# A change to a kernel

A Trainium2 kernel in raw Bass. Each change is traced through the code before it is run; then its result is given, and at the end why.

## The inputs

From the reference program:

~~~python
kernel_name = 'mk_gnn_ffn_d2_gnn_r8_2711c7'
~~~

The reference program's inputs, by name, type and shape:

~~~text
x: float32 [12500, 256]
src: int32 [212500]
dst: int32 [212500]
L0_gnn_W: float32 [256, 256]
L0_gnn_att_src: float32 [4, 64]
L0_gnn_att_dst: float32 [4, 64]
L0_gnn_bias: float32 [256]
L0_ffn_Wr: float32 [256, 8]
L0_ffn_br: float32 [8]
L0_ffn_W1: float32 [8, 256, 256]
L0_ffn_b1: float32 [8, 256]
L0_ffn_g1: float32 [8, 256]
L0_ffn_be1: float32 [8, 256]
L0_ffn_m1: float32 [8, 256]
L0_ffn_v1: float32 [8, 256]
L0_ffn_W2: float32 [8, 256, 256]
L0_ffn_b2: float32 [8, 256]
L0_ffn_g2: float32 [8, 256]
L0_ffn_be2: float32 [8, 256]
L0_ffn_m2: float32 [8, 256]
L0_ffn_v2: float32 [8, 256]
L0_ffn_Wo: float32 [8, 256, 256]
L0_ffn_bo: float32 [8, 256]
L1_gnn_W: float32 [256, 256]
L1_gnn_att_src: float32 [8, 32]
L1_gnn_att_dst: float32 [8, 32]
L1_gnn_bias: float32 [256]
L1_gnn_gamma: float32 [256]
L1_gnn_beta: float32 [256]
L1_ffn_W_gat: float32 [256, 16]
L1_ffn_att_src: float32 [4, 4]
L1_ffn_att_dst: float32 [4, 4]
L1_ffn_b_gat: float32 [16]
L1_ffn_ln_gamma: float32 [16]
L1_ffn_ln_beta: float32 [16]
L1_ffn_W1: float32 [4, 256, 512]
L1_ffn_b1: float32 [4, 512]
L1_ffn_W2: float32 [4, 512, 256]
L1_ffn_b2: float32 [4, 256]
L1_ffn_edge_index: int32 [2, 131072]
~~~

## The kernel

This version passes the check below. Parts that the changes do not touch are left out, as marked.

~~~python
from contextlib import ExitStack
import concourse.bass as bass
from concourse import mybir
ALU = mybir.AluOpType
ACT = mybir.ActivationFunctionType
AX = mybir.AxisListType
F32 = mybir.dt.float32
I32 = mybir.dt.int32
P = 128
NODES, DIM = 12500, 256
NB = -(-NODES // P)
CHUNK = 4
# ... lines 13 to 31 left out
class Ctx:
# ... lines 33 to 45 left out
    def ps(self, name, shape, dt=F32):
        return self.stack.enter_context(self.nc.psum_tensor(f"{self.stage}_{name}", list(shape), dt))
# ... lines 48 to 60 left out
def make_constants(nc, c):
    K = {
        "ident": c.sb("ident", [P, P]), "ones": c.sb("ones", [P, P]),
# ... lines 64 to 67 left out
    with nc.Block() as block:
        @block.gpsimd
        def _(pool):
            nc.gpsimd.memset(K["ident"][:, :], 0.0).then_inc(filled, 1)
            nc.gpsimd.memset(K["ones"][:, :], 1.0).then_inc(filled, 1)
# ... lines 73 to 77 left out
            nc.gpsimd.affine_select(out=K["ident"][:, :], in_=K["ident"][:, :], compare_op=ALU.not_equal, fill=1.0,
# ... lines 79 to 84 left out
def sort_keys(nc, K, name, src, dst, keys, tag, own, tables):
# ... lines 86 to 98 left out
    with Ctx(nc, name) as c:
# ... lines 100 to 102 left out
        across = [c.ps(f"across{q}", [P, 4, P]) for q in range(Q)]
# ... lines 104 to 115 left out
        with nc.Block() as block:
# ... lines 117 to 211 left out
            def _(pe):
                for j in range(1, PB + 1):
                    for there, at in ((0, place_of(LB, j)), (j, (place_of(LB, j) + 1 + j) % 2)):
                        pe.wait_ge(stepped, 2 * (ahead(j) + there))
                        for q in range(Q):
                            for h in range(4):
                                mm = nc.tensor.transpose(across[q][:, h, :],
                                                         keys[at][:, (4 * q + h) * P:(4 * q + h + 1) * P],
                                                         K["ident"][:, :])
# ... lines 221 to 226 left out
class FirstTables:
    SLOTS, LOT, STORES = 7, 8, 4
    def __init__(self, nc, K, name, xin, ws, table, ready):
        self.nc, self.K, self.name, self.ws, self.ready = nc, K, name, ws, ready
# ... lines 231 to 235 left out
    def place(self, c):
# ... lines 237 to 244 left out
        self.xTp = [c.ps(f"xTp{h}", [P, KC, 2, P]) for h in range(2)]
        self.hp = [c.ps(f"hp{j}", [P, 512]) for j in range(2)]
# ... lines 247 to 334 left out
    def multiply(self, pe, slot):
        nc, pairs = self.nc, self.pairs[slot]
        def turn(n):
# ... lines 338 to 340 left out
            for k in range(KC):
                for j in range(2):
                    mm = nc.tensor.transpose(self.xTp[n % 2][:, k, j, :], self.xn[n % self.LOT][:, j, k * P:(k + 1) * P],
                                             self.K["ident"][:, :])
# ... lines 345 to 360 left out
class RouterOrder:
    SLOTS, LOCAL, SEP, PIECES = 6, 4, 32, 7
    def __init__(self, nc, K, c, name, src, dst, sorted_keys, seps, firsts, start, count):
        self.nc, self.K, self.src, self.dst, self.start, self.count = nc, K, src, dst, start, count
# ... lines 365 to 426 left out
    def turn(self, pe, banks, count):
        pe.wait_ge(self.turn_ready, count)
        for q, bank in enumerate(banks):
            for h in range(4):
                mm = self.nc.tensor.transpose(bank[:, h, :], self.keys[0][:, (4 * q + h) * P:(4 * q + h + 1) * P],
                                              self.K["ident"][:, :])
            mm.then_inc(self.turned, 1)
    def vector(self, dve, banks):
        nc, K, keys, M = self.nc, self.K, self.keys, self.M
# ... lines 436 to 576 left out
class EdgeSums:
    G, LAG = 42, 1
    def __init__(self, nc, K, c, cols, H, F, table, sorted_keys, start, count, nodes, made, fill, rsum, endi, has):
        self.nc, self.K, self.cols, self.H, self.table = nc, K, cols, H, table
# ... lines 581 to 605 left out
        spare = every[:, cols * X - 2 * (cols + 1):]
        self.dst, self.dstf = spare[:, 0:cols + 1].bitcast(I32), spare[:, cols + 1:2 * (cols + 1)]
        self.lone, self.run = spare[:, 0:cols], spare[:, cols + 1:2 * cols + 1]
# ... lines 609 to 620 left out
        dst, dstf, inner, before = self.dst, self.dstf, self.lone, self.run
# ... lines 622 to 653 left out
        nc, G = self.nc, self.G
# ... lines 655 to 685 left out
        nc, H, W, X = self.nc, self.H, self.W, self.X
# ... lines 687 to 714 left out
        nc, H, W, D = self.nc, self.H, self.W, self.D
# ... lines 716 to 730 left out
    def finish(self):
        nc, K, H, W, D, X, NG = self.nc, self.K, self.H, self.W, self.D, self.X, self.NG
        col, n = self.span(NG)
        with Ctx(nc, "rf") as c:
            turned = c.ps("turned", [P, 3, P])
            backp = c.ps("backp", [P, 2, W])
# ... lines 737 to 746 left out
            with nc.Block() as block:
# ... lines 748 to 758 left out
                def _(pe):
                    pe.wait_ge(spread, 1)
                    for q, t in enumerate((self.edge[:, 0:W], wide[:, 0, :], wide[:, 1, :])):
                        mm = nc.tensor.transpose(turned[0:W, q, :], t, K["ident"][:, :])
                    mm.then_inc(rows_turned, 1)
                    pe.wait_ge(state_ready, 1)
                    for q, t in enumerate((total, high)):
                        mm = nc.tensor.transpose(backp[:, q, :], t[0:W, 0:P], K["ident"][0:W, 0:W])
# ... lines 767 to 779 left out
                def _(dve):
# ... lines 781 to 808 left out
                    link(copy(wide[:, 1, :], backp[:, 1, :]))
# ... lines 810 to 815 left out
                    link(tt(join[:, 1, :], join[:, 1, :], backp[:, 0, :], ALU.mult))
# ... lines 817 to 819 left out
def edge_layout(nc, K, name, keys, cols, lay, lasts, arena):
    KB = cols // P
    assert keys.shape[1] == cols and KB % 4 == 0
    with Ctx(nc, name) as c:
        node, nodef = c.sb("node", [P, cols], I32), c.sb("nodef", [P, cols + 2])
        spare = lambda q: arena[:, q * (cols + 1):q * (cols + 1) + cols]
        work, away = spare(0).bitcast(I32), spare(1).bitcast(I32)
        srcf, low, pads, step = (spare(q) for q in range(2, 6))
# ... lines 828 to 832 left out
        before = c.sb("before", [P, 1])
# ... lines 834 to 837 left out
        turnp = [c.ps(f"turnp{j}", [P, 4, P]) for j in range(4)]
        besidep, tallyp, countp = (c.ps(n, [P, 2, P]) for n in ("besidep", "tallyp", "countp"))
# ... lines 840 to 848 left out
        here, there, after = nodef[:, 1:cols + 1], nodef[:, 0:cols], nodef[:, 2:cols + 2]
        with nc.Block() as block:
# ... lines 851 to 883 left out
            def _(pe):
                def turn(g):
# ... lines 886 to 888 left out
                    for j in range(4):
                        mm = nc.tensor.transpose(turnp[g % 4][:, j, :], fields[f][:, k + j, :], K["ident"][:, :])
# ... lines 891 to 908 left out
                nc.tensor.matmul(countp[:, 1, 0:NB], K["ones"][:, :], tally[:, :], start=True, stop=True)\
                    .then_inc(counted, 1)
            @block.vector
            def _(dve):
# ... lines 913 to 923 left out
                link(copy(beside[:, 1:P + 1], K["ident"][:, :]))
# ... lines 925 to 930 left out
                dve.wait_ge(src_done, 1)
                link(ts(work, node[:, :], P - 1, None, ALU.bitwise_and))
                dve.sem_inc(low_ready, 1)
                link(ts(pads, here, float(NB * P), -4.0 * P, ALU.is_ge, ALU.mult))
                dve.wait_ge(low_done, 1)
                link(stt(out=low, in0=low, scalar=-1.0, in1=pads, op0=ALU.mult, op1=ALU.add))
                dve.sem_inc(mark_ready, 1)
                dve.wait_ge(beside_in, 1)
                link(copy(nodef[:, 0:1], besidep[:, 0, 0:1]))
                link(copy(nodef[:, cols + 1:cols + 2], besidep[:, 0, 1:2]))
                link(nc.vector.memset(nodef[0:1, 0:1], -1.0))
                link(tt(ends[:, :, 0, :], tiled(here), tiled(there), ALU.not_equal))
                link(tt(ends[:, :, 1, :], tiled(here), tiled(after), ALU.not_equal))
                link(nc.vector.tensor_reduce(cont[:, :, :], ends[:, :, :, :], AX.X, ALU.max))
                link(ts(cont[:, :, :], cont[:, :, :], LOW, None, ALU.mult))
                dve.sem_inc(cont_ready, 1)
                for g in range(len(groups) // 2):
                    take(g)
                link(ts(headi[:, 0, :], tiled(node[:, :])[:, :, 0], P - 1, None, ALU.bitwise_and))
                link(ts(headi[:, 1, :], tiled(node[:, :])[:, :, 0], 7, None, ALU.arith_shift_right))
                link(copy(headf[:, :, :], headi[:, :, :]))
                dve.wait_ge(turned, len(groups) // 2)
                for q, t in enumerate((srcf, pads)):
                    link(tt(tiled(t), K["iota"][:, :].unsqueeze(1).to_broadcast([P, KB, P]),
                            headf[:, q, :].unsqueeze(2).to_broadcast([P, KB, P]), ALU.is_equal))
                dve.sem_inc(head_ready, 1)
                dve.wait_ge(numbered, 2)
                link(copy(before[:, :], minus[:, :]))
                link(ts(upto[:, :], K["iota"][:, :], before[:, 0:1], None, ALU.is_gt))
                for g in range(len(groups) // 2, len(groups)):
                    take(g)
                dve.wait_ge(tallied, 1)
                link(copy(tally[:, :], tallyp[:, 0, 0:NB]))
                dve.sem_inc(tally_ready, 1)
                dve.wait_ge(reach_in, 16)
                link(ts(away, reach[:, 0:cols], -1.0, before[:, 0:1], ALU.mult, ALU.add))
                link(ts(away, away, P - 1, None, ALU.bitwise_and))
                link(tt(step, reach[:, 1:cols + 1], reach[:, 0:cols], ALU.subtract))
                link(tt(side[:, :, 1], away, step, ALU.is_ge))
                dve.sem_inc(mark_ready, 1)
                dve.wait_ge(counted, 1)
                link(nc.vector.tensor_tensor_scan(tile[:, :], K["ones"][:, 0:NB], countp[:, 1, 0:NB], -1.0, ALU.mult,
                                                  ALU.add))
                link(tt(tile[:, :], tile[:, :], countp[:, 1, 0:NB], ALU.subtract))
                link(tt(tile[:, :], tile[:, :], countp[:, 0, 0:NB], ALU.add))
                link(copy(tilei[:, :], tile[:, :]))
                link(ts(rank[:, :], tilei[:, :], LOT - 1, None, ALU.bitwise_and))
                link(ts(tilei[:, :], tilei[:, :], 2, 9, ALU.arith_shift_right, ALU.logical_shift_left))
                link(tt(rank[:, :], rank[:, :], tilei[:, :], ALU.bitwise_or))
                assert LOT == 4 and P == 128
                link(tt(lasts, rank[:, :], quadi[:, 0:1].to_broadcast([P, NB]), ALU.bitwise_or))
def sum_messages(nc, K, name, tiles, H, table, lay, sums, room, beside):
    W, R, D, G, T = DIM + H, DIM + 2 * H, DIM // H, H // 4, SPAN
    N = tiles // T
    LOTS, LEAD, BANKS, RING = T // LOT, 3, 4, 4
    HEAD = T // 2
    STEPS = 19
    WC, AC = slice(DIM, DIM + H), slice(DIM, DIM + 2 * H)
    HELD = 4
    assert tiles % T == 0 and N % 2 == 1 and H % 4 == 0 and T % BANKS == 0 and LOTS % RING == 0 and LOTS % HELD == 0
    with Ctx(nc, name) as c:
        slot = [room[:, a * T * R:(a + 1) * T * R].rearrange("p (t r) -> p t r", r=R) for a in range(2)]
        now = room[:, 2 * T * R:2 * T * R + HELD * LOT * W].rearrange("p (s w) -> p s w", w=W)
        carried = c.sb("carried", [P, W])
        src = [c.sb(f"src{a}", [P, T], I32) for a in range(2)]
        side = [c.sb(f"side{a}", [P, T, 2]) for a in range(2)]
        mark, keep = ([side[a][:, :, q] for a in range(2)] for q in range(2))
        ends = [c.sb(f"ends{a}", [P, 2, P]) for a in range(2)]
        fm, lm = ([ends[a][:, q, :] for a in range(2)] for q in range(2))
        both_cont = [c.sb(f"cont{a}", [P, T, 2]) for a in range(2)]
        cont = [both_cont[a][:, :, :].rearrange("p t q -> p q t") for a in range(2)]
        to = [c.sb(f"to{q}", [P, LOT, P]) for q in range(RING)]
        inn, innt = c.sb("inn", [P, P]), c.sb("innt", [P, T])
        fill, fwd, ad, bwd = (c.sb(n, [P, G, P]) for n in ("fill", "fwd", "ad", "bwd"))
        score, low = c.sb("score", [P, 2, G, P]), c.sb("low", [P, G, P])
        tails, cin = c.sb("tails", [P, 2, G, T]), c.sb("cin", [P, 2, G, T])
        over = c.sb("over", [P, 2, G, T + 1])
        heads, cinb = c.sb("heads", [P, G, T]), c.sb("cinb", [P, G, T])
        passb = c.sb("passb", [P, G, T + 1])
        fixc = c.sb("fixc", [P, G])
# ... lines 1011 to 1017 stand in the diff
             "a_turned", "d_turned", "f_turned", "weighed", "exp_ready", "fix_exp", "fix_ready", "fixed", "corrected",
             "msg_ready", "cleared", "scanned", "picked", "absolute", "to_ready", "summed", "added", "passed"))
        held = [c.sem(f"held{s}") for s in range(HELD)]
        METAS = 1 + P // T + 1
        with nc.Block() as block:
            @block.sync
            def _(sp):
                def load_src(a, k):
                    sp.dma_start(src[a][:, :], lay["srcs"][:, bass.ds(k * T, T)]).then_inc(src_in[a], 16)
                def load_meta(a, k):
                    sp.dma_start(side[a][:, :, :], lay["side"][:, bass.ds(k * T, T), :]).then_inc(meta_in[a], 16)
                    for q in range(P // T):
                        sp.dma_start(ends[a][q * T:(q + 1) * T, :, :].rearrange("t q e -> t (q e)"),
                                     lay["ends"][bass.ds(k * (2 * T * P), 2 * T * P)].rearrange("(t e) -> t e", e=2 * P))\
                          .then_inc(meta_in[a], 16)
                    sp.dma_start(both_cont[a][:, :, :].rearrange("p t q -> p (t q)"),
                                 lay["cont"][bass.ds(k * (2 * T), 2 * T)].partition_broadcast(P))\
                      .then_inc(meta_in[a], 16)
                def again(a, k, turn):
                    sp.wait_ge(landed[a], turn * (16 * T) + 16 * T)
                    load_src(a, k)
                    if k > 2:
                        keep_lots(k - 3, range(LOTS // 2, LOTS))
                        load_meta(1 - a, k - 1)
                    keep_lots(k - 2, range(LOTS // 2))
                def keep_lots(k, lots):
                    for q in lots:
                        sp.wait_ge(added, k * T + (q + 1) * LOT + BANKS)
                        s = q % HELD
                        sp.dma_start(sums[bass.ds((k * LOTS + q) * P, P), :],
                                     now[:, s * LOT:(s + 1) * LOT, :].rearrange("p u w -> p (u w)"))\
                          .then_inc(held[s], 16)
                for a in range(2):
                    load_src(a, a)
                    load_meta(a, a)
                if beside is not None:
                    beside(sp)
                again(0, 2, 0)
                for i in range(N // 2 - 1):
                    again(1, i * 2 + 3, i)
                    again(0, i * 2 + 4, i + 1)
                keep_lots(N - 3, range(LOTS // 2, LOTS))
                load_meta(0, N - 1)
                for k in (N - 2, N - 1):
                    keep_lots(k, range(LOTS))
                for s in range(HELD):
                    sp.wait_ge(held[s], N * LOTS // HELD * 16)
            @block.gpsimd
            def _(pool):
                def gather(a, u):
                    nc.gpsimd.indirect_dma_start(
                        slot[a][:, u, :], None, table,
                        bass.IndirectOffsetOnAxis(ap=src[a][:, u:u + 1], axis=0)).then_inc(landed[a], 16)
                def again(i, r):
                    pool.wait_ge(src_in[r], i * 16 + 32)
                    for q in range(LOTS):
                        pool.wait_ge(summed, i * (2 * T) + r * T + (q + 1) * LOT + RING * LOT)
                        pool.sem_inc(passed, 1)
                        for u in range(LOT):
                            gather(r, q * LOT + u)
                for a in range(2):
                    pool.wait_ge(src_in[a], 16)
                    pool.sem_inc(passed, 1)
                    for u in range(T):
                        gather(a, u)
                for i in range(N // 2 - 1):
                    for r in range(2):
                        again(i, r)
                again(N // 2 - 1, 0)
            @block.scalar
            def _(act):
                def rows_to(a, k, q, turn):
                    act.wait_ge(meta_in[a], turn * (16 * METAS) + 16 * METAS)
                    act.wait_ge(summed, k * T + (q + 1) * LOT)
                    s = q % RING
                    for u in range(LOT):
                        ab = nc.scalar.activation(to[s][:, u, :], K["iota"][:, :], ACT.Abs,
                                                  bias=mark[a][:, q * LOT + u:q * LOT + u + 1])
                    ab.then_inc(absolute, 1)
                    act.wait_ge(absolute, k * LOTS + q + 1)
                    nc.scalar.activation(to[s][:, :, :], to[s][:, :, :], ACT.Relu, bias=K["ones"][:, 0:1], scale=-1.0)\
                      .then_inc(to_ready, 1)
                def weights(a, k):
                    act.wait_ge(d_turned, k + 1)
                    nc.scalar.activation(slot[a][:, :, WC], backp[:, 0:G * P].rearrange("p (h t) -> p t h", t=T),
                                         ACT.Exp).then_inc(exp_ready, 1)
                    act.wait_ge(f_turned, k + 1)
                    nc.scalar.activation(fix[0:1, :], firstp[0:1, 0:G * P].rearrange("p (h t) -> p h t", t=T)[:, :, 0],
                                         ACT.Exp).then_inc(fix_exp, 1)
                def pick(a, k, turn):
                    act.wait_ge(landed[a], turn * (16 * T) + 16 * T)
                    act.wait_ge(weighed, k * STEPS)
                    nc.scalar.copy(asrc[:, :, :], slot[a][:, :, AC].rearrange("p t h -> p h t")).then_inc(picked, 1)
                def early(a, k, turn):
                    rows_to(a, k, 0, turn)
                    weights(a, k)
                    for q in range(1, LOTS // 2 + 1):
                        rows_to(a, k, q, turn)
                def late(a, k, turn):
                    for q in range(LOTS // 2 + 1, LOTS):
                        rows_to(a, k, q, turn)
                act.sem_inc(summed, RING * LOT)
                pick(0, 0, 0)
                early(0, 0, 0)
                for i in range(N // 2 - 1):
                    pick(1, i * 2 + 1, i)
                    late(0, i * 2, i)
                    early(1, i * 2 + 1, i)
                    pick(0, i * 2 + 2, i + 1)
                    late(1, i * 2 + 1, i)
                    early(0, i * 2 + 2, i + 1)
                pick(1, N - 2, N // 2 - 1)
                late(0, N - 3, N // 2 - 1)
                early(1, N - 2, N // 2 - 1)
                late(1, N - 2, N // 2 - 1)
                pick(0, N - 1, N // 2)
                early(0, N - 1, N // 2)
                late(0, N - 1, N // 2)
            @block.tensor
            def _(pe):
                def turn_in(k):
                    pe.wait_ge(picked, k + 1)
                    for g in range(2 * G):
                        mm = nc.tensor.transpose(inp[:, g * P:(g + 1) * P],
                                                 asrc[:, 4 * g:4 * g + 4, :].rearrange("p h t -> p (h t)"),
                                                 K["ident"][:, :])
                    mm.then_inc(a_turned, 1)
                def turn_back(k):
                    pe.wait_ge(weighed, k * STEPS + 17)
                    for g in range(G):
                        mm = nc.tensor.transpose(backp[:, g * P:(g + 1) * P], low[:, g, :], K["ident"][:, :])
                    mm.then_inc(d_turned, 1)
                    pe.wait_ge(weighed, k * STEPS + 19)
                    for g in range(G):
                        mm = nc.tensor.transpose(firstp[0:1, g * P:(g + 1) * P], fixc[:, g:g + 1], K["ident"][:, :])
                    mm.then_inc(f_turned, 1)
                def correct(k):
                    pe.wait_ge(to_ready, k * LOTS + 1)
                    pe.wait_ge(fix_ready, k + 1)
                    nc.tensor.matmul(fixp[:, 0:H], to[0][0:1, 0, :], fix[0:1, :], start=True, stop=True)\
                      .then_inc(fixed, 1)
# ... lines 1159 to 1164 stand in the diff
                def early(a, k):
                    for u in range(HEAD):
                        add_up(a, k, u)
                        if u == 1:
                            correct(k)
                def both(b, a, k):
                    turn_in(k)
                    for u in range(HEAD, T):
                        if u == HEAD + 15:
                            turn_back(k)
                        add_up(b, k - 1, u)
                    early(a, k)
                turn_in(0)
                turn_back(0)
                early(0, 0)
                for i in range(N // 2 - 1):
                    both(0, 1, i * 2 + 1)
                    both(1, 0, i * 2 + 2)
                both(0, 1, N - 2)
                for u in range(HEAD, T):
                    add_up(1, N - 2, u)
                turn_in(N - 1)
                turn_back(N - 1)
                early(0, N - 1)
                for u in range(HEAD, T):
                    add_up(0, N - 1, u)
            @block.vector
            def _(dve):
                tt, stt, ts = nc.vector.tensor_tensor, nc.vector.scalar_tensor_tensor, nc.vector.tensor_scalar
                scan, turn32 = nc.vector.tensor_tensor_scan, nc.vector.transpose
                back = lambda x: x[:, ::-1]
                wide = lambda x: x.rearrange("p q g e -> p (q g e)")
                def weigh(s, a, k, turn):
                    done = lambda n: dve.wait_ge(weighed, k * STEPS + n)
                    halved = lambda n: dve.wait_ge(scanned, k * 5 + n)
                    if s == 0:
                        dve.wait_ge(meta_in[a], turn * (16 * METAS) + 16 * METAS)
                        nc.vector.tensor_copy(over[:, :, :, 0:1], over[:, :, :, T:T + 1]).then_inc(weighed, 1)
                        ts(innt[:, :], cont[a][:, 0, :], 0.0, None, ALU.is_equal).then_inc(weighed, 1)
                        ts(inn[:, :], fm[a], 0.0, None, ALU.is_equal).then_inc(weighed, 1)
                        dve.wait_ge(a_turned, k + 1)
                        for g in range(G):
                            m = stt(out=fill[:, g, :], in0=fm[a], scalar=0.0, in1=inp[:, (G + g) * P:(G + g + 1) * P],
                                    op0=ALU.is_lt, op1=ALU.mult)
                        m.then_inc(weighed, 1)
                    elif s == 1:
                        for g in range(G):
                            m = scan(fwd[:, g, :], fm[a], inp[:, g * P:(g + 1) * P], LOW, ALU.add, ALU.max)
                        m.then_inc(weighed, 1)
                        done(4)
                        for g in range(G):
                            m = scan(ad[:, g, :], inn[:, :], fill[:, g, :], 0.0, ALU.mult, ALU.add)
                        m.then_inc(weighed, 1)
                    elif s == 2:
                        done(6)
                        for q, x in enumerate((fwd, ad)):
                            for g in range(G):
                                m = turn32(tails[:, q, g, :], x[:, g, P - T:P])
                        m.then_inc(weighed, 1)
                    elif s == 3:
                        done(7)
                        for g in range(G):
                            m = scan(over[:, 0, g, 1:T + 1], cont[a][:, 0, :], tails[:, 0, g, :], over[:, 0, g, 0:1],
                                     ALU.add, ALU.max)
                        for g in range(G):
                            m = scan(over[:, 1, g, 1:T + 1], innt[:, :], tails[:, 1, g, :], over[:, 1, g, 0:1],
                                     ALU.mult, ALU.add)
                        m.then_inc(weighed, 1)
                    elif s == 4:
                        done(8)
                        for q in range(2):
                            for g in range(G):
                                m = turn32(cin[:, q, g, :], over[:, q, g, 0:T])
                        m.then_inc(weighed, 1)
                    elif s == 5:
                        done(9)
                        for g in range(G):
                            m = scan(fwd[:, g, :], fm[a], fwd[:, g, :], cin[:, 0, g, T - 1:T], ALU.add, ALU.max)
                        m.then_inc(scanned, 1)
                        for g in range(G):
                            m = scan(ad[:, g, :], inn[:, :], fill[:, g, :], cin[:, 1, g, T - 1:T], ALU.mult, ALU.add)
                        m.then_inc(weighed, 1)
                    elif s == 6:
# ... lines 1248 to 1252 left out
                        tt(score[:, 0, :, :], inp[:, 0:G * P].rearrange("p (g e) -> p g e", e=P), ad[:, :, :], ALU.add)\
# ... lines 1254 to 1303 left out
                def add(a, k, u, alone=False):
# ... lines 1305 to 1307 left out
                    if u == 0:
                        dve.wait_ge(fixed, k + 1)
                        for cs, w in ((slice(0, DIM), D), (WC, 1)):
                            m = stt(out=carried[:, cs].rearrange("p (h d) -> p h d", h=H),
                                    in0=fixp[:, 0:H].unsqueeze(2).to_broadcast([P, H, w]), scalar=1.0,
# ... lines 1313 to 1438 left out
def node_tables(nc, K, name, xin, ws, table, bias):
# ... lines 1440 to 1442 left out
    with Ctx(nc, name) as c:
# ... lines 1444 to 1453 left out
        xTp = [c.ps(f"xTp{h}", [P, KC, 2, P]) for h in range(2)]
        hp = [[c.ps(f"hp{h}{j}", [P, 512]) for j in range(2)] for h in range(2)]
# ... lines 1456 to 1463 left out
        with nc.Block() as block:
# ... lines 1465 to 1547 left out
            def _(pe):
                def turn(n):
                    pe.wait_ge(xn_ready, n + 1)
                    for k in range(KC):
                        for j in range(2):
                            mm = nc.tensor.transpose(xTp[n % 2][:, k, j, :], xn[n % 2][:, j, k * P:(k + 1) * P],
                                                     K["ident"][:, :])
# ... lines 1555 to 1576 left out
def finish_and_route(nc, K, name, acc, H, xin, xout, gamma, ws, table, keep, arena, sums, start, count, fill):
# ... lines 1578 to 1583 left out
    with Ctx(nc, name) as c:
# ... lines 1585 to 1600 left out
        xTp = [c.ps(f"xTp{h}", [P, KC, 2, P]) for h in range(2)]
        hp = [c.ps(f"hp{h}", [P, 2, C]) for h in range(2)]
# ... lines 1603 to 1614 left out
        with nc.Block() as block:
# ... lines 1616 to 1692 left out
            def _(pe):
                def turn(n):
# ... lines 1695 to 1697 left out
                    for k in range(KC):
                        for j in range(2):
                            mm = nc.tensor.transpose(xTp[n % 2][:, k, j, :], xn[n % 2][:, j, k * P:(k + 1) * P],
                                                     K["ident"][:, :])
# ... lines 1702 to 1821 left out
def mix_experts(nc, K, name, acc, H, bias, xin, xout, beta, lifted, w, order, sums):
# ... lines 1823 to 1830 left out
    with Ctx(nc, name) as c:
# ... lines 1832 to 1841 left out
        h1p = [c.ps(f"h1p{m}", [P, NT]) for m in range(KC)]
        h2p = [c.ps(f"h2p{m}", [P, NT]) for m in range(KC)]
        yp = [c.ps(f"yp{m}", [P, 2, DIM]) for m in range(2)]
        tp = [c.ps(f"tp{m}", [P, CHUNK, P]) for m in range(2)]
# ... lines 1846 to 1855 left out
        with nc.Block() as block:
# ... lines 1857 to 1945 left out
            def _(pe):
                pe.wait_ge(w_in, 16 * w["loads"])
                def turn(i, J=CHUNK):
                    pe.wait_ge(xn_ready, i + 1)
                    for k in range(KC):
                        for j in range(J):
                            mm = nc.tensor.transpose(tp[k][:, j, :], xn[:, j, k * P:(k + 1) * P], K["ident"][:, :])
# ... lines 1953 to 2112 left out
def expert_outputs(nc, K, name, xin, z, w, edges, room):
# ... lines 2114 to 2122 left out
    with Ctx(nc, name) as c:
# ... lines 2124 to 2128 left out
        hp = [c.ps(f"hp{m}", [P, NT]) for m in range(HC)]
        yp = [c.ps(f"yp{m}", [P, 2, DIM]) for m in range(2)]
        tp = [c.ps(f"tp{m}", [P, CHUNK, P]) for m in range(2)]
# ... lines 2132 to 2137 left out
        with nc.Block() as block:
# ... lines 2139 to 2204 left out
            def _(pe):
                def turn(i, J=CHUNK):
                    pe.wait_ge(xn_ready, i + 1)
                    for k in range(KC):
                        for j in range(J):
                            mm = nc.tensor.transpose(tp[k][:, j, :], xn[:, j, k * P:(k + 1) * P], K["ident"][:, :])
# ... lines 2211 to 2286 left out
def choose_and_sum(nc, K, name, rsum, endi, has, H, NE, asn, adn, hn, bias, gamma, beta, xin, z, out, arena):
    F, X = H * NE, 2 * H + H * NE
# ... lines 2289 to 2292 left out
    with Ctx(nc, name) as c:
# ... lines 2294 to 2310 left out
        rest = [c.ps(f"rest{s}", [P, 2, DIM]) for s in range(YS)]
# ... lines 2312 to 2320 left out
        with nc.Block() as block:
# ... lines 2322 to 2353 left out
            def _(act):
# ... lines 2355 to 2372 left out
                def widen(part, n):
# ... lines 2374 to 2376 left out
                    for j in range(2):
                        for e in range(1, NE):
                            m = nc.scalar.activation(diag[n % DS][:, j, e - 1, :], K["ident"][:, :], ACT.Identity,
# ... lines 2380 to 2488 left out
        K = make_constants(nc, c)
        xs = [dram(f"x{j}", (ROWS, DIM)) for j in range(4)]
        heads = [a[f"L{q}_gnn_att_src"].shape[0] for q in range(2)]
        H, NE = a["L1_ffn_att_src"].shape
# ... lines 2493 to 2587 left out
~~~

## The check

Each version is built for the chip and then run in the instruction-level simulator with its race detector on. The run must end, and the outputs must be finite and agree with the reference within bounds. A version can fail by a data race, a semaphore race, a deadlock, NaN or inf, wrong values, a read of memory that it has not written, or a refusal by the build. The simulator fills memory that was never written with NaN and refuses most reads of bytes that still belong to an earlier tile.

## Change 1, to the kernel above

~~~diff
--- before.py
+++ after.py
@@ -1011,7 +1011,8 @@
         asrc = c.sb("asrc", [P, 2 * H, T])
         fix = c.sb("fix", [1, H])
         sump = [c.ps(f"sump{j}", [P, 512]) for j in range(BANKS)]
-        inp, backp, firstp, fixp = (c.ps(n, [P, 512]) for n in ("inp", "backp", "firstp", "fixp"))
+        inp, backp, smallp, spare = (c.ps(n, [P, 512]) for n in ("inp", "backp", "smallp", "spare"))
+        firstp, fixp = smallp[:, 0:G * P], smallp[:, G * P:G * P + H]
         src_in, meta_in, landed = ([c.sem(f"{n}{a}") for a in range(2)] for n in ("src_in", "meta_in", "landed"))
         (a_turned, d_turned, f_turned, weighed, exp_ready, fix_exp, fix_ready, fixed, corrected, msg_ready, cleared,
          scanned, picked, absolute, to_ready, summed, added, passed) = (c.sem(n) for n in (
@@ -1159,6 +1160,7 @@
                 def add_up(a, k, u):
                     if u % LOT == 0:
                         pe.wait_ge(to_ready, k * LOTS + u // LOT + 1)
+                    nc.tensor.matmul(spare[:, 0:P], K["ident"][:, :], K["ones"][:, :], start=True, stop=True)
                     pe.wait_ge(msg_ready, k * T + u + 1)
                     nc.tensor.matmul(sump[u % BANKS][:, 0:W], to[u // LOT % RING][:, u % LOT, :], slot[a][:, u, 0:W],
                                      start=True, stop=True).then_inc(summed, 1)
~~~

### Trace

1. The diff, hunk by hunk.
 - PSUM allocation: the `firstp` and `fixp` banks become one bank `smallp`, and a new `spare` takes the freed bank. `firstp` is now columns 0:G*P of `smallp`, and `fixp` is columns G*P:G*P+H.
 - `add_up`: one matmul is added, from `K["ident"]` and `K["ones"]` into `spare[:, 0:P]`. It sits between the `to_ready` and `msg_ready` waits and has no semaphore increment.

2. Space and shapes. Before: four `sump` and four named banks, eight in all. After: four plus `inp, backp, smallp, spare`, again eight of 2 KiB. `inp` holds `2 * G` blocks of 128 in 512 columns, so G is at most 2. With `G = H // 4` and `H % 4 == 0`, H is at most 8. `smallp` then needs at most 256 + 8 = 264 columns, inside 512, and the two ranges are disjoint.

3. Do the uses still index correctly? `firstp[0:1, g * P:(g + 1) * P]` for g below G stays in 0:256. `fixp[:, 0:H]` spans its view exactly. Slicing, `rearrange` and `unsqueeze` now act on access patterns, which support them. ACT slices `firstp[0:1, 0:G * P]`, the whole width of the view, and reads every T-th column of it. The printed lines contain no wider use.

4. Does one writer's start flag damage the other's data? The Trainium skill's PSUM page says `first_mm` clears written bits over the bank and quadrants, not data. Each `firstp` block is a single transpose and `fixp` is one matmul with `start=True, stop=True`. No accumulation group is left open across the other write, so cleared bits lose no sum.

5. Can PE write `fixp` for k while ACT reads `firstp` for k in the same bank? ACT waits `f_turned, k + 1`, reads `firstp`, writes `fix` and increments `fix_exp`. `correct(k)` waits `fix_ready, k + 1` and then reads `fix`. The step raising `fix_ready` is left out. Since the matmul consumes `fix`, which ACT's Exp writes from `firstp`, the old dependency already has to include completion of that Exp. The Exp completes after its PSUM read, which separates the two accesses.

6. Can PE write `firstp` for k+1 while DVE reads `fixp` for k? Take k = 0. `early(0, 0)` issues `correct(0)` after u = 1, and DVE's `add` at u == 0 waits `fixed, 1` before reading `fixp`. PE next enters `both(0, 1, 1)`. `tails` and `turn32` fit T = 32, so HEAD = 16 and `turn_back(1)` comes at u = 31, after `add_up(0, 0, 30)`. That call waited `msg_ready` at 31 and overwrote bank 30 % 4 = 2. Its only waits are `to_ready` and `msg_ready`, so reuse of `sump` has to be protected through them: tile 26 must already have been drained. The drain of tile 26 follows u = 0 on strict FIFO DVE, with a completion signal behind it. The `fixp` read is therefore complete, and `weighed >= 36` and 38 add further waits. The `add` and message lines behind this are partly left out.

7. Middle and last trips. For any k, `both` repeats the same order with k - 1 tiles through 30 before `turn_back(k)`. At the end, `both(0, 1, N - 2)` is followed by all of `add_up(1, N - 2, 16..31)`, then `turn_back(N - 1)`. That is one tile further on, so the margin is larger. `turn_back(0)` has no earlier `fixp` reader in this stage.

8. Could two PE writes into `smallp` collide as different row tiles? `correct` contracts one row, `to[0][0:1, 0, :]`, whereas `firstp` transposes contract 128. Between `firstp` k and `fixp` k stands the ACT read; between `fixp` k and `firstp` k+1 stands the DVE read. They never fly together.

9. The added matmul. Its stationary operand is [128,128] fp32 SBUF, its moving operand [128,128], its output 128 columns in one bank: legal. `ident` and `ones` are filled in the earlier constants block and only read here. Products are finite ones. Nothing reads `spare`.

10. Is the repeated write to `spare` unordered? Every writer is PE with full rows. The TensorE page states that matmuls start and complete in program order; only weight loads may be pulled ahead, and this load reads constants. The neighbouring real matmul still follows the `msg_ready` wait and keeps `summed`, so all counts are unchanged. No wait is added or moved and no increment is removed, hence no new cycle.

11. Weighing. No certain fault appears. The riskiest new access is the `firstp` transpose of tile group k+1 in the bank where DVE read `fixp` of group k; `pe.wait_ge(msg_ready, k * T + u + 1)` in the preceding `add_up` closes it, with `fix_ready` closing the opposite side. The residual risk is a bank race hidden in the omitted DVE lines. The forecast is a pass.

Verdict before the run: it passes the check (chance of passing: 88 in 100).

### Result

The version passed the check. It also gave the right result on a Trainium2 chip.

## Why change 1 passed

A near version failed with a data race:

~~~text
PsumBankConflict: PSUM bank conflict (core 0): DVE READ(g0sm_fixp) and the earlier PE WRITE(g0sm_fixp) both use PSUM bank 7, partitions 0-31, and nothing orders them: the earlier instruction is PE instruction #682 and engine DVE is only synchronized with PE instructions through #677.
Prior Instruction I-14384 :  PE Matmult wait:S[g0sm_to_ready]>=2 out=[dt.float32@g0sm_fixp_set+256:[[512, 128], [1, 128]]] in=[dt.float32@k_ones_set:[[128, 128], [1, 128]], dt.float32@k_ident_set:[[128, 128], [1, 128]]] start_tensor_calc=True stop_tensor_calc=True tile_size=(128, 128) tile_position=(0, 0) 
[cut]
~~~

From that version to this one:

~~~diff
--- before.py
+++ after.py
@@ -1012,5 +1012,6 @@
         fix = c.sb("fix", [1, H])
         sump = [c.ps(f"sump{j}", [P, 512]) for j in range(BANKS)]
-        inp, backp, firstp, fixp = (c.ps(n, [P, 512]) for n in ("inp", "backp", "firstp", "fixp"))
+        inp, backp, smallp, spare = (c.ps(n, [P, 512]) for n in ("inp", "backp", "smallp", "spare"))
+        firstp, fixp = smallp[:, 0:G * P], smallp[:, G * P:G * P + H]
         src_in, meta_in, landed = ([c.sem(f"{n}{a}") for a in range(2)] for n in ("src_in", "meta_in", "landed"))
         (a_turned, d_turned, f_turned, weighed, exp_ready, fix_exp, fix_ready, fixed, corrected, msg_ready, cleared,
@@ -1160,5 +1161,5 @@
                     if u % LOT == 0:
                         pe.wait_ge(to_ready, k * LOTS + u // LOT + 1)
-                    nc.tensor.matmul(fixp[:, DIM:DIM + P], K["ident"][:, :], K["ones"][:, :], start=True, stop=True)
+                    nc.tensor.matmul(spare[:, 0:P], K["ident"][:, :], K["ones"][:, :], start=True, stop=True)
                     pe.wait_ge(msg_ready, k * T + u + 1)
                     nc.tensor.matmul(sump[u % BANKS][:, 0:W], to[u // LOT % RING][:, u % LOT, :], slot[a][:, u, 0:W],
~~~

The rule, from the message and the Trainium skill's PSUM page, is that two engines may not touch one bank and 32-partition quadrant at once, even at disjoint columns.

`smallp` shares a bank between `firstp` and `fixp`, so the DVE read of `fixp` could most easily meet a later PE write. Here the first such write is in `turn_back(k + 1)`. That call follows `add_up` of the old group through u = 30, which waited at `pe.wait_ge(msg_ready, k * T + u + 1)`; it also waits on `weighed`. On the other side, `pe.wait_ge(fix_ready, k + 1)` holds the `fixp` write until `fix`, made by ACT from `firstp`, is ready. The left-out lines must complete both chains; they are not printed, so this part is inferred.

The near version put the added matmul in `fixp[:, DIM:DIM + P]`. Its message names a write at offset 256 from ident and ones, under `to_ready` >= 2, which is u = 4 of group 0. It precedes the `msg_ready` wait of its own tile. DVE was synchronized through PE #677, likely the `correct` matmul; counting the printed order from there, #682 is that u = 4 matmul. The target `spare[:, 0:P]` has no reader in the printed lines, so the unordered writes meet no other engine.

The trace in hindsight. Step 6 decided it, with steps 5 and 10 closing the other side and the added matmul. The numbers recount: `turn_back(1)` waits for 19 + 17 = 36 and 19 + 19 = 38, comes at u = 31, and tile 30 uses bank 2 as tile 26 did; `smallp` needs at most 264 columns. Step 6 inferred the drain of tile 26 from left-out lines, and step 5 inferred who raises `fix_ready`. The pass settles for the simulator the doubt about a bank race hidden there; the chip's right result is a separate observation. Step 6 took T = 32 from `turn32`, as `SPAN` is not printed.

To carry over. When two PSUM tensors are merged into one bank, or a matmul is added ahead of a wait, check every PE, DVE and ACT access to that bank and quadrant against every access there by another engine, reads included and whatever the columns, and find what orders each pair, such as a wait.
